# A change to a kernel

A Trainium2 kernel in raw Bass. Each change is traced through the code before it is run; then its result is given, and at the end why.

## The inputs

From the reference program:

~~~python
kernel_name = 'mk_perceiver_d2_seqx_r8_4eccc6'
~~~

The reference program's inputs, by name, type and shape:

~~~text
x: float32 [8, 32, 256]
ctx_2048: float32 [8, 512, 256]
mask_BxS2_bk0: bool [8, 512]
L0_attn_norm_w: float32 [256]
L0_attn_norm_b: float32 [256]
L0_attn_x_proj_w: float32 [256, 256]
L0_attn_dt_proj_w: float32 [256, 128]
L0_attn_dt_proj_b: float32 [256]
L0_attn_A_log: float32 [256, 64]
L0_attn_D_param: float32 [256]
L0_attn_out_proj_w: float32 [256, 256]
L0_ffn_gate_w: float32 [256, 64]
L0_ffn_bias: float32 [64]
L0_ffn_w_gate: float32 [64, 256, 96]
L0_ffn_w_up: float32 [64, 256, 96]
L0_ffn_w_down: float32 [64, 96, 256]
L0_ffn_ws_gate: float32 [256, 96]
L0_ffn_ws_up: float32 [256, 96]
L0_ffn_ws_down: float32 [96, 256]
L1_xattn_Wq: float32 [256, 256]
L1_xattn_bq: float32 [256]
L1_xattn_Wkv: float32 [256, 512]
L1_xattn_bkv: float32 [512]
L1_xattn_Wp: float32 [256, 256]
L1_xattn_bp: float32 [256]
L1_attn_W_in: float32 [1024, 256]
L1_attn_conv_w: float32 [512, 1, 4]
L1_attn_conv_b: float32 [512]
L1_attn_W_out: float32 [256, 512]
L1_attn_W_mlp1: float32 [1024, 256]
L1_attn_W_mlp2: float32 [256, 1024]
L1_ffn_gate_weight: float32 [16, 256]
L1_ffn_w_gate: float32 [16, 256, 176]
L1_ffn_w_up: float32 [16, 256, 176]
L1_ffn_w_down: float32 [16, 176, 256]
L1_ffn_ws_gate: float32 [256, 352]
L1_ffn_ws_up: float32 [256, 352]
L1_ffn_ws_down: float32 [352, 256]
~~~

## The kernel

This version passes the check below. Parts that the changes do not touch are left out, as marked.

~~~python
import concourse.bass as bass
from concourse import mybir
from contextlib import ExitStack
F32 = mybir.dt.float32
BF16 = mybir.dt.bfloat16
F16 = mybir.dt.float16
I32 = mybir.dt.int32
ALU = mybir.AluOpType
ACT = mybir.ActivationFunctionType
AX = mybir.AxisListType
ds = bass.ds
P = 128
B, L, D = 8, 32, 256
T = B * L
TC = T // P
KC = D // P
S = 512
NK = B * S
NKC = NK // P
LN_EPS = 1e-5
NEG = 1e30
# ... lines 22 to 37 left out
H, HD = 16, 16
# ... lines 39 to 43 left out
        self.eng, self.sem, self.n = eng, sem, 0
# ... lines 45 to 58 left out
    def vector(self, dve, step, out, in_, done=None, each=None):
# ... lines 60 to 86 left out
def transpose_tokens(nc, psum_bank, src, ident):
    out = psum_bank.rearrange("p (k t) -> p k t", k=KC)
    for t in range(TC):
        for k in range(KC):
            last = nc.tensor.transpose(out[:, k, t * P:(t + 1) * P], src[:, t, k * P:(k + 1) * P], ident[:, :])
    return last
def keep_warm(nc, g, bank, count, width=4):
    moving = g["onesb"][:, :].unsqueeze(1).to_broadcast([P, width, P])
    for _ in range(count):
        nc.tensor.matmul(bank[:, 0:width * P].rearrange("p (a b) -> p a b", a=width), g["identb"][:, :], moving,
                         start=True, stop=True)
def scope(nc):
    ctx = ExitStack()
    def sb(name, shape, dt=F32):
        return ctx.enter_context(nc.sbuf_tensor(name, shape, dt))
    def banks(name):
        return ctx.enter_context(nc.psum_tensor(name, [P, 8, 512], F32))
    def sem(name):
        return ctx.enter_context(nc.semaphore(name))
# ... lines 106 to 108 left out
    g["ident"] = sb("ident", [P, P])
# ... lines 110 to 112 left out
    g["before"] = sb("before_bf16", [P, P], BF16)
# ... lines 114 to 121 left out
def xattn0_stage(nc, d, g):
    ctx, sb, banks, sem = scope(nc)
    x, ident, identb = g["x"], g["ident"], g["identb"]
    with ctx:
# ... lines 126 to 139 left out
        ps = banks("a_psum")
# ... lines 141 to 157 left out
        with nc.Block() as block:
            @block.sync
            def _(sp):
                sp.dma_start(x[:, :, :], d["x"].rearrange("(t p) c -> p t c", p=P)).then_inc(g["x_in"], 16)
                sp.dma_start(mask_i[:, :, :], d["mask"]).then_inc(mask_in, 16)
                for t in range(TC):
                    half = slice(t * NK // TC, (t + 1) * NK // TC)
                    sp.dma_start(ctxT[:, :, half], d["ctxT"][:, :, half]).then_inc(ctxT_in[t], 16)
                for t in range(TC):
                    half = slice(t * NKC // TC, (t + 1) * NKC // TC)
                    sp.dma_start(ctxk[:, half, :], d["ctx"][:, half, :]).then_inc(ctx_in[t], 16)
# ... lines 169 to 208 left out
            def _(act):
                ln.scalar(act)
                act.wait_ge(xnT_psum, 1)
                nc.scalar.activation(xnT[:, :, :], ps[:, 7, :].rearrange("p (k t) -> p k t", k=KC),
                                     ACT.Copy).then_inc(xnT_ready, 1)
                for t in range(TC):
                    act.wait_ge(max_ready, t + 1)
                    nc.scalar.activation(ex[:, t, :], sc[:, t, :], ACT.Exp, bias=nmax[:, t:t + 1],
                                         accum_out=den[:, t:t + 1]).then_inc(exp_ready, 1)
                for t in range(TC):
                    act.wait_ge(expT_psum, t + 1)
                    nc.scalar.activation(exT[:, t, :, :], ps[:, 2 + t, :].rearrange("p (c q) -> p c q", q=P),
                                         ACT.Copy).then_inc(expT_ready, 1)
            @block.tensor
            def _(pe):
                pe.wait_ge(consts, 9)
                pe.wait_ge(xn_ready, 1)
                transpose_tokens(nc, ps[:, 7, :], xn, ident).then_inc(xnT_psum, 1)
# ... lines 227 to 250 left out
def scan_stage(nc, d, g):
    ctx, sb, banks, sem = scope(nc)
    x, ident = g["x"], g["ident"]
    DCH = D // P
    NT = 4
# ... lines 256 to 260 left out
    with ctx:
# ... lines 262 to 265 left out
        A = sb("b_A", [P, DCH, N])
# ... lines 267 to 283 left out
        ps = banks("b_psum")
# ... lines 285 to 288 left out
        w_in = sem("b_w_in")
# ... lines 290 to 319 left out
        out_psum = sem("b_out_psum")
# ... lines 321 to 333 left out
        with nc.Block() as block:
            @block.sync
            def _(sp):
                for dst, name in ((xpT, "xprojT"), (dtwT, "dtwT"), (cols, "cols0"), (A, "A_log"), (outwT, "outwT")):
                    sp.dma_start(dst[:], d[name]).then_inc(w_in, 16)
# ... lines 339 to 366 left out
            def _(dve):
# ... lines 368 to 371 left out
                dve.wait_ge(w_in, 80)
# ... lines 373 to 424 left out
                dve.wait_ge(out_psum, 1)
                step(nc.vector.tensor_tensor(x[:, :, :], x[:, :, :], ps[:, 6:8, 0:D], ALU.add))
            @block.scalar
            def _(act):
# ... lines 429 to 431 left out
                act.wait_ge(w_in, 80)
# ... lines 433 to 435 left out
                for k in range(DCH):
                    astep(nc.scalar.activation(sp_l[:, k, :], ps[:, 4, k * T:(k + 1) * T], ACT.Abs,
                                               bias=cols[:, 2, k:k + 1]))
                for k in range(DCH):
                    nc.scalar.activation(sp_e[:, k, :], sp_l[:, k, :], ACT.Exp, scale=-1.0).then_inc(spe_ready, 1)
# ... lines 441 to 445 left out
                def diagonal(n, t):
                    nc.scalar.activation(bdiag[t][:, n:n + 1, :], ident[:, :].unsqueeze(1), ACT.Copy,
                                         scale=bc[:, t, n:n + 1]).then_inc(act_diag_ready, 1)
# ... lines 449 to 453 left out
                def decay(c, n, m, s):
# ... lines 455 to 457 left out
                    for j in range(NT):
                        nc.scalar.activation(out[:, :, j, :, 1:L], src, ACT.Exp,
                                             scale=A[:, c, n * NT + j:n * NT + j + 1]).then_inc(dA_ready, 1)
                    for at in late[first + m * SPARE:first + (m + 1) * SPARE]:
                        diagonal(*at)
                    if m == TILES + UN:
                        act.wait_ge(y_psum, 1)
                        nc.scalar.activation(yT[:, 0, :], ps[:, 4, 0:T], ACT.Copy).then_inc(yT_ready, 1)
                tiles_of(decay)
            @block.tensor
            def _(pe):
# ... lines 469 to 471 left out
                transpose_tokens(nc, ps[:, 1, :], z, ident).then_inc(zT_psum, 1)
                keep_warm(nc, g, ps[:, 7, :], 13)
                pe.wait_ge(znT_ready, 1)
                pe.wait_ge(w_in, 80)
# ... lines 476 to 514 left out
                def project(c):
                    pe.wait_ge(yT_ready, c + 1)
                    for t in range(TC):
                        last = nc.tensor.matmul(ps[:, 6 + t, 0:D], yT[:, c, t * P:(t + 1) * P], outwT[:, c, :],
                                                start=(c == 0), stop=(c == DCH - 1))
                    return last
# ... lines 521 to 538 left out
                project(1).then_inc(out_psum, 1)
# ... lines 540 to 571 left out
PAIRS = GRP // 2
# ... lines 573 to 610 left out
def moe0_stage(nc, d, g):
    ctx, sb, banks, sem = scope(nc)
    x, ident = g["x"], g["ident"]
    XT, GU, AT, ST, OUT, ACC = range(6)
    with ctx:
# ... lines 616 to 628 left out
        back = [sb(f"c_back{s}", [P, PAIRS, T]) for s in range(3)]
# ... lines 630 to 643 left out
        r.bias = sb("c_bias", [P, E0])
# ... lines 645 to 651 left out
        ps = banks("c_psum")
# ... lines 653 to 657 left out
        out_psum = ps[:, OUT, :].rearrange("p (q c) -> p q c", q=PAIRS)
# ... lines 659 to 696 left out
        with nc.Block() as block:
            @block.sync
            def _(sp):
                sp.dma_start(gate_w[:, :, :], d["gatec"]).then_inc(small_in, 16)
                sp.dma_start(r.bias[:, :], d["bias0"]).then_inc(small_in, 16)
# ... lines 702 to 707 left out
            def _(pool):
                nc.gpsimd.memset(r.ext[:, :, E0:], NEG).then_inc(pads_ready, 1)
                nc.gpsimd.memset(r.gext[:, :, G0:], NEG).then_inc(pads_ready, 1)
# ... lines 711 to 717 left out
                nc.gpsimd.tensor_tensor(xr[:, :, :], xn[:, :, :], xp[0][:, :, :], ALU.subtract).then_inc(rest_ready, 1)
                pool.wait_ge(part_ready, 2)
                pool.wait_ge(rest_ready, 1)
                nc.gpsimd.tensor_tensor(xp[2][:, :, :], xr[:, :, :], xp[1][:, :, :], ALU.subtract).then_inc(part_ready, 1)
# ... lines 722 to 732 left out
            def _(dve):
# ... lines 734 to 762 left out
                def keep_back(grp):
# ... lines 764 to 766 left out
                    nc.vector.tensor_copy(back[grp % 3][:, :, :], st_psum).then_inc(back_ready, 1)
                def keep_out(grp):
# ... lines 769 to 771 left out
                    nc.vector.tensor_copy(out[grp % 2][:, :, :], out_psum).then_inc(out_ready, 1)
# ... lines 773 to 786 left out
            def _(act):
                ln.scalar(act)
                act.wait_ge(xnT_done, 1)
                nc.scalar.activation(xnT[:, :, :], ps[:, OUT, :].rearrange("p (k t) -> p k t", k=KC),
                                     ACT.Copy).then_inc(xnT_ready, 1)
                act.wait_ge(xn_ready, 1)
                nc.scalar.activation(xp[0][:, :, :], xn[:, :, :], ACT.Copy).then_inc(part_ready, 1)
# ... lines 794 to 801 left out
                nc.scalar.activation(xp[1][:, :, :], xr[:, :, :], ACT.Copy).then_inc(part_ready, 1)
                act.wait_ge(shared_aT_done, 1)
                nc.scalar.activation(shared_aT[:, :, :], at_psum, ACT.Copy).then_inc(shared_aT_ready, 1)
                act.wait_ge(pads_ready, 6)
                def keep_gathered(grp):
# ... lines 807 to 809 left out
                    nc.scalar.activation(xT[grp % 2][:, :, 0:SLOTS], xt_psum, ACT.Copy).then_inc(xT_ready, 1)
# ... lines 811 to 815 left out
                def keep_aT(grp):
# ... lines 817 to 819 left out
                    nc.scalar.activation(aT[grp % 2][:, :, :], at_psum, ACT.Copy).then_inc(aT_ready, 1)
# ... lines 821 to 828 left out
            def _(pe):
# ... lines 830 to 834 left out
                transpose_tokens(nc, ps[:, OUT, :], xn, ident).then_inc(xnT_done, 1)
# ... lines 836 to 864 left out
                    last = nc.tensor.matmul(count_psum[:, t, :], g["before"][:, :], r.selb[:, t, :], start=(t == 0), stop=True)
# ... lines 866 to 944 left out
def moe_stage(nc, d, g, moe):
    ctx, sb, banks, sem = scope(nc)
    x, ident = g["x"], g["ident"]
    nm = moe.name
# ... lines 949 to 952 left out
    with ctx:
# ... lines 954 to 972 left out
        ps = banks(nm + "_psum")
# ... lines 974 to 1006 left out
        with nc.Block() as block:
# ... lines 1008 to 1011 left out
            def _(pool):
                nc.gpsimd.memset(r.ext[:, :, experts:], NEG).then_inc(pads_ready, 1)
# ... lines 1014 to 1040 left out
            def _(act):
                ln.scalar(act)
                act.wait_ge(xnT_psum, 1)
                nc.scalar.activation(xnT[:, :, :], ps[:, 6, :].rearrange("p (k t) -> p k t", k=KC),
                                     ACT.Copy).then_inc(xnT_ready, 1)
                act.preload_act_table(ACT.Exp)
                act.wait_ge(max_ready, 1)
                nc.scalar.activation(r.scores[:, :, :], r.logit[:, :, :], ACT.Exp).then_inc(score_ready, 1)
# ... lines 1049 to 1068 left out
                def half(grp, s, t, q, i, end):
# ... lines 1070 to 1075 left out
            def _(pe):
                keep_warm(nc, g, ps[:, 7, :], 17)
                pe.wait_ge(xn_ready, 1)
                transpose_tokens(nc, ps[:, 6, :], xn, ident).then_inc(xnT_psum, 1)
# ... lines 1080 to 1118 left out
                def half(grp, s, t, q, i, end):
# ... lines 1120 to 1142 left out
    step(nc.vector.tensor_reduce(absmax, f3, AX.X, ALU.max, apply_absolute_value=True))
# ... lines 1144 to 1160 left out
def kv_stage(nc, d, g):
    ctx, sb, banks, sem = scope(nc)
    x, ident, identb = g["x"], g["ident"], g["identb"]
    STEPS = NKC // KPS
    KEYS = KPS * P
    with ctx:
# ... lines 1167 to 1190 left out
        ps = banks("k_psum")
# ... lines 1192 to 1197 left out
        w_in = sem("k_w_in")
# ... lines 1199 to 1227 left out
        with nc.Block() as block:
            @block.sync
            def _(sp):
                sp.dma_start(bkv[:, :], d["bkv"]).then_inc(bias_in, 16)
                for dst, name in ((wq, "wq"), (bq, "bq"), (wkv, "wkv")):
                    sp.dma_start(dst[:], d[name]).then_inc(w_in, 16)
# ... lines 1234 to 1244 left out
            def _(dve):
# ... lines 1246 to 1249 left out
                dve.wait_ge(w_in, 48)
                step(nc.vector.tensor_scalar(bq[:, :], bq[:, :], HD ** -0.5, None, ALU.mult))
                dve.wait_ge(q_psum, 1)
                step(nc.vector.scalar_tensor_tensor(qf[:, :, :], ps[:, 5, :].rearrange("p (t c) -> p t c", t=TC), HD ** -0.5,
                                                    bq[:, :].unsqueeze(1).to_broadcast([P, TC, D]), ALU.mult, ALU.add))
# ... lines 1255 to 1261 left out
                def quantize_keys(m, s, i, more):
                    step.n = m * CH + lead
                    k4 = psum_kv(s, 0).rearrange("p c (h e) -> p c h e", e=HD)
                    i3 = ki[:, :, :].rearrange("p c (h e) -> p (c h) e", e=HD)
                    i4 = ki[:, :, :].rearrange("p c (h e) -> p c h e", e=HD)
# ... lines 1267 to 1269 left out
                    step(nc.vector.tensor_reduce(am4, k4, AX.X, ALU.max, apply_absolute_value=True))
                    step(nc.vector.tensor_scalar(sc[:, :], am[:, :], 1.0 / 127.0, 1e-8, ALU.mult, ALU.max))
                    step(nc.vector.reciprocal(rs[:, :], sc[:, :]))
                    nc.vector.tensor_tensor(i4, k4, rs4.unsqueeze(3).to_broadcast([P, KPS, H, HD]), ALU.mult).then_inc(k_read, 1)
                    dve.wait_ge(k_read, m + 3)
                    step(nc.vector.tensor_scalar(i3, i3, ROUND, ROUND, ALU.add, ALU.subtract))
                    dve.wait_ge(rest_ready, m + 1)
                    nc.vector.tensor_tensor(kq[s][:, :, :].rearrange("p c (h e) -> p (c h) e", e=HD), i3,
                                            sc[:, :].unsqueeze(2).to_broadcast([P, KPS * H, HD]), ALU.mult).then_inc(kq_ready, 1)
                    if isinstance(m, int) and m == STEPS - 1:
# ... lines 1280 to 1282 left out
                        nc.vector.tensor_tensor(rest[s][:, :, :], kq[s][:, :, :], parts[s][:, 0],
                                                ALU.subtract).then_inc(rest_ready, 1)
# ... lines 1285 to 1287 left out
                        nc.vector.tensor_tensor(parts[s][:, 2], rest[s][:, :, :], parts[s][:, 1],
                                                ALU.subtract).then_inc(part2_ready, 1)
                    dve.wait_ge(v_read, m + 3)
                    dve.wait_ge(vmax_ready, m + 1)
                    step(nc.vector.tensor_reduce(vstep[:, :], v[:, ds(m * KPS, KPS), :].rearrange("p c n -> p n c"), AX.X,
# ... lines 1293 to 1299 left out
            def _(pool):
                nc.gpsimd.memset(bias_rows[:, :], 0.0).then_inc(bias_ready, 1)
                pool.wait_ge(bias_in, 16)
                for q in range(K_PARTS - 1):
                    pool.wait_ge(bias_ready, 2 + 2 * q)
                    nc.gpsimd.tensor_tensor(bias_rest[q][:, :], ([bkv] + bias_rest)[q][:, :], bias_part[q][:, :],
                                            ALU.subtract).then_inc(bias_ready, 1)
                pool.sem_inc(rest_ready, 2)
                def split(m, s, i, more):
# ... lines 1309 to 1311 left out
                    nc.gpsimd.tensor_tensor(rest[s][:, :, :], kq[s][:, :, :], parts[s][:, 0], ALU.subtract).then_inc(rest_ready, 1)
                    pool.wait_ge(part1_ready, m + 1)
                    nc.gpsimd.tensor_tensor(parts[s][:, 2], rest[s][:, :, :], parts[s][:, 1], ALU.subtract).then_inc(part2_ready, 1)
                all_steps(pool, split)
            @block.scalar
            def _(act):
# ... lines 1318 to 1320 left out
                nc.scalar.activation(bias_part[0][:, :], bkv[:, :], ACT.Copy).then_inc(bias_ready, 1)
                for q in range(1, K_PARTS):
                    act.wait_ge(bias_ready, 1 + 2 * q)
                    nc.scalar.activation(bias_part[q][:, :], bias_rest[q - 1][:, :], ACT.Copy).then_inc(bias_ready, 1)
                    if q == 1:
                        act.wait_ge(xnT_psum, 1)
                        nc.scalar.activation(xnT[:, :, :], ps[:, 4, :].rearrange("p (k t) -> p k t", k=KC),
                                             ACT.Copy).then_inc(xnT_ready, 1)
                act.wait_ge(bias_ready, 2 * K_PARTS)
                for q in range(K_PARTS):
                    row = slice(32 * q, 32 * q + 1)
                    nc.scalar.activation(bias_rows[row, :], bias_part[q][row, :], ACT.Copy).then_inc(bias_ready, 1)
                act.preload_act_table(ACT.Copy)
                act.sem_inc(kT_ready, 2)
                act.sem_inc(v_read, 2)
                def copy_values(m, s):
                    act.wait_ge(kv_psum, m + 1)
                    nc.scalar.activation(v[:, ds(m * KPS, KPS), :], psum_kv(s, 1), ACT.Copy).then_inc(v_read, 1)
                def copy_turned(m, s, i):
                    act.wait_ge(kT_psum, m + 3)
                    act.wait_ge(kT_stored[s], i * 16 + 16)
                    nc.scalar.activation(kT[s][:, :, :], psT[s], ACT.Copy).then_inc(kT_ready, 1)
# ... lines 1343 to 1345 left out
                def split(m, s, i, more):
                    act.wait_ge(kq_ready, m + 1)
                    act.wait_ge(kT_psum, m + 1)
                    nc.scalar.activation(parts[s][:, 0], kq[s][:, :, :], ACT.Copy).then_inc(part0_ready, 1)
# ... lines 1350 to 1356 left out
                    nc.scalar.activation(parts[s][:, 1], rest[s][:, :, :], ACT.Copy).then_inc(part1_ready, 1)
# ... lines 1358 to 1366 left out
            def _(pe):
                pe.sem_inc(kT_psum, 2)
                keep_warm(nc, g, ps[:, 7, :], 10)
                pe.wait_ge(xn_ready, 1)
                transpose_tokens(nc, ps[:, 4, :], xn, ident).then_inc(xnT_psum, 1)
                pe.wait_ge(xnT_ready, 1)
                pe.wait_ge(w_in, 48)
# ... lines 1374 to 1378 left out
                def project(m, s, i):
                    pe.wait_ge(cT_in[s], i * 16 + 16)
                    pe.wait_ge(k_read, m + 1)
                    pe.wait_ge(v_read, m + 1)
                    for part in range(2):
                        cols = slice(part * D, (part + 1) * D)
                        for j in range(KPS):
                            for k in range(KC):
                                nc.tensor.matmul(psum_kv(s, part)[:, j, :], cT[s][:, k, j * P:(j + 1) * P], wkv[:, k, cols],
                                                 start=(k == 0), stop=False)
                            last = nc.tensor.matmul(psum_kv(s, part)[:, j, :], g["onesb"][0:K_PARTS * 32, :],
                                                    bias_rows[:, cols], start=False, stop=True)
                    last.then_inc(kv_psum, 1)
                def turn(m, s, i, more):
                    if more:
                        project(m + 2, s, i + 1)
                    else:
                        pe.wait_ge(k_read, STEPS + 1)
                        keep_warm(nc, g, ps[:, 0, :], 12 if s == 0 else 6)
# ... lines 1398 to 1406 left out
                for s in range(2):
                    project(s, s, 0)
                all_steps(pe, turn)
LOG255 = 5.541263545158426
HALF_ULP_ONE = 1024.0
def xattn1_stage(nc, d, g):
    ctx, sb, banks, sem = scope(nc)
    x, ident, identb = g["x"], g["ident"], g["identb"]
    QT = 4
    QUARTER = NK // QT
    CPQ = QUARTER // P
    APH = TC * QT
    HPB = 4
    LOADED = 16 * len(PRODUCTS)
    BY_DMA = (0,)
    BY_PE = tuple(j for j in range(APH) if j // QT not in BY_DMA)
    EVEN = tuple(j for j in BY_PE if j % 2 == 0)
    ODD = tuple(j for j in BY_PE if j % 2 == 1)
    RING = tuple(j for j in BY_PE if j < 2) + ("values",) + tuple(j for j in BY_PE if j >= 2)
    TURN_BANK = 6
    with ctx:
        wp = sb("d_wp", [P, KC, D])
        bp = sb("d_bp", [P, D])
        spent = g["w0_early"][:, :, :].rearrange("p s f -> p (s f)")
        qs = g["qs"]
        qT = sb("d_qT", [P, H, T], BF16)
        kst = [sb(f"d_kst{s}", [QROWS, NK], BF16) for s in range(2)]
        ident16 = sb("d_ident_f16", [P, P], F16)
# ... lines 1435 to 1441 stand in the diff
        e = [sb(f"d_e{j}", [P, QUARTER])[:, :] for j in range(4)] \
            + [spent[:, j * QUARTER:(j + 1) * QUARTER] for j in range(4)]
        r = [sb(f"d_rounded{t}", [P, NK], F16) for t in range(TC)]
        pT = [sb(f"d_probsT{s}", [P, TC, NKC, P], F16) for s in range(2)]
        unlift = sb("d_minus_1024", [P, P], F16)
        vall = sb("d_v_absmax", [P, D])
        sv = sb("d_v_scale", [P, D])
        rsv = sb("d_v_rscale", [P, D])
# ... lines 1450 to 1455 stand in the diff
        flatb = flat.bitcast(BF16)
        chain = sem("d_dve_chain")
        w_in = sem("d_w_in")
        k_in = [sem(f"d_k_in{s}") for s in range(2)]
        ident_ready = sem("d_ident_ready")
        qT_psum = sem("d_qT_psum")
        qTa_ready = sem("d_qTa_ready")
        qTv_ready = sem("d_qTv_ready")
        scores_ready = sem("d_scores_ready")
        nm_ready = sem("d_nm_ready")
        mb_ready = sem("d_mb_ready")
        e_ready = sem("d_e_ready")
        lift_ready = sem("d_lift_ready")
        r_ready = sem("d_r_ready")
        turn_psum = sem("d_turn_psum")
        turned_in = [sem(f"d_turned_in{t}") for t in range(TC)]
        even_copied = sem("d_even_copied")
        odd_copied = sem("d_odd_copied")
        av_done = sem("d_av_done")
        vall_ready = sem("d_vall_ready")
        rsv_ready = sem("d_rsv_ready")
        vhf_ready = sem("d_vhf_ready")
        vh_ready = sem("d_vh_ready")
# ... lines 1479 to 1485 stand in the diff
        def rounds(body):
            for m in range(H + 2):
                body(m)
        def quarter(m, j):
            slot = (m * APH + j) % 3
# ... lines 1491 to 1495 left out
        def head_cols(h):
            return slice(h * HD, (h + 1) * HD)
        def tile_of(a, j):
            t, f = j // QT, j % QT
            return a[t][:, f * QUARTER:(f + 1) * QUARTER]
        with nc.Block() as block:
            @block.sync
            def _(sp):
                for s in range(2):
                    sp.wait_ge(g["kT_stored"][s], 16 * (NKC // KPS // 2 + 1))
                parts = d["kT_scratch"].rearrange("(q c) n -> q c n", q=K_PARTS)
                def load_keys(row, s):
                    for j, (_, pk) in enumerate(PRODUCTS):
                        sp.dma_start(kst[s][j:QROWS:len(PRODUCTS), :], parts[pk, row:row + HD, :]).then_inc(k_in[s], 16)
                for s in range(2):
                    load_keys(s * HD, s)
                for dst, name in ((wp, "wp"), (bp, "bp")):
# ... lines 1513 to 1522 stand in the diff
                    if m + 2 < H:
                        sp.wait_ge(scores_ready, m * APH + APH)
                        load_keys((m + 2) * HD, m % 2)
                    if 1 in BY_DMA:
                        turn_unit(m, 1)
            @block.gpsimd
            def _(pool):
                nc.gpsimd.partition_all_reduce(vall[:, :], g["vam"][:, :], P, RMAX).then_inc(vall_ready, 1)
                nc.gpsimd.memset(unlift[:, :], -HALF_ULP_ONE).then_inc(ident_ready, 1)
                pool.wait_ge(rsv_ready, 1)
                def scale_values(m, s):
                    cols = slice(m * HD, (m + 1) * HD)
                    if m >= 2:
                        pool.wait_ge(vh_ready, m - 1)
                    nc.gpsimd.tensor_tensor(vhf[s][:, :, :], g["v"][:, :, cols],
                                            rsv[:, cols].unsqueeze(1).to_broadcast([P, NKC, HD]), ALU.mult).then_inc(vhf_ready, 1)
                def round_head(m, s):
# ... lines 1540 to 1551 stand in the diff
                    round_head(m, m % 2)
            @block.vector
# ... lines 1554 to 1561 stand in the diff
                                          flatb[0:QROWS, b * HPB * T:(b + 1) * HPB * T]
                                          .rearrange("p (h t) -> p h t", h=HPB)).then_inc(qTv_ready, 1)
                def value_scale():
                    dve.wait_ge(vall_ready, 1)
                    step(nc.vector.tensor_scalar(sv[:, :], vall[:, :], 1.0 / 127.0, 1e-8, ALU.mult, ALU.max))
                    nc.vector.reciprocal(rsv[:, :], sv[:, :]).then_inc(rsv_ready, 1)
                def search(m, j):
                    t, f = j // QT, j % QT
                    dve.wait_ge(scores_ready, m * APH + (j + 1))
                    nc.vector.tensor_reduce(nm[:, t, m:m + 1, f:f + 1], quarter(m, j).unsqueeze(1), AX.X, ALU.max,
# ... lines 1572 to 1579 stand in the diff
                    if 3 <= m < H + 2:
                        dve.wait_ge(av_done, m)
                    nc.vector.tensor_scalar(pT[1 - m % 2][:, t, f * CPQ:(f + 1) * CPQ, :].rearrange("p c q -> p (c q)"),
                                            turn_tile(m, j), -HALF_ULP_ONE, None, ALU.add).then_inc(even_copied, 1)
                def finish(m):
                    dve.wait_ge(av_done, m + 1)
                    nc.vector.tensor_copy(o[:, :, head_cols(m - 2)], ps[:, turn_bank(m, "values"), 0:TC * HD]
                                          .rearrange("p (t e) -> p t e", t=TC)).then_inc(o_ready, 1)
                def round_values(m):
                    s = m % 2
                    dve.wait_ge(vhf_ready, m + 1)
                    if 2 <= m < H:
# ... lines 1592 to 1598 stand in the diff
                        if m == 0 and j == 2:
                            value_scale()
                        if j in EVEN and 1 <= m < H + 1:
# ... lines 1602 to 1626 stand in the diff
                for b in (0, 2):
                    act.wait_ge(qT_psum, b + 1)
                    nc.scalar.activation(qT[0:QROWS, b * HPB:(b + 1) * HPB, :],
                                         flatb[0:QROWS, b * HPB * T:(b + 1) * HPB * T]
                                         .rearrange("p (h t) -> p h t", h=HPB), ACT.Copy).then_inc(qTa_ready, 1)
                def exps(m, j):
                    t, f = j // QT, j % QT
                    act.wait_ge(nm_ready, m * APH + (j + 1))
                    if 1 <= m < H:
                        act.wait_ge(r_ready, m * APH + (j + 1 - APH))
                    nc.scalar.activation(e[j].unsqueeze(1), quarter(m, j).unsqueeze(1), ACT.Exp, bias=nm[:, t, m:m + 1, f],
                                         accum_out=zp[:, t, m:m + 1, f]).then_inc(e_ready, 1)
                    if f == QT - 1:
                        act.wait_ge(mb_ready, m * TC + (t + 1))
                        nc.scalar.activation(lift[t][:, :].unsqueeze(1), nm[:, t, m:m + 1, :], ACT.Exp, scale=-1.0,
                                             bias=mb[:, t, m:m + 1, QT - 1]).then_inc(lift_ready, 1)
                def copy_odd(m, j):
                    t, f = j // QT, j % QT
                    act.wait_ge(turn_psum, m * len(BY_PE) + (BY_PE.index(j) + 1 - len(BY_PE)))
                    if 3 <= m < H + 2:
# ... lines 1647 to 1664 stand in the diff
                    for t in range(TC):
                        q = hd * TC + t
                        last = nc.tensor.transpose(flatb[0:QROWS, q * P:(q + 1) * P], qs[:, t, hd, 0:QROWS], identb[:, :])
                    if hd % HPB == HPB - 1:
                        last.then_inc(qT_psum, 1)
                pe.sem_inc(av_done, 2)
# ... lines 1671 to 1673 left out
                def scores(m, j):
                    t, f = j // QT, j % QT
                    if j == 0:
                        pe.wait_ge(k_in[m % 2], (m // 2 + 1) * LOADED)
                    if 1 <= m < H or j >= 3:
                        pe.wait_ge(e_ready, m * APH + (j - 2))
# ... lines 1680 to 1684 left out
                def bank_free(m, use):
                    at = m * len(RING) + RING.index(use) - 2
                    while at >= 0:
                        back, before = at // len(RING), RING[at % len(RING)]
                        if before == "values" and back >= 2:
                            pe.wait_ge(o_ready, back - 1)
                            return
                        if before != "values" and 1 <= back <= H:
                            copied, some = ((even_copied, EVEN), (odd_copied, ODD))[before % 2]
                            pe.wait_ge(copied, (back - 1) * len(some) + some.index(before) + 1)
# ... lines 1695 to 1701 stand in the diff
                                                   ident16[:, :])
                    last.then_inc(turn_psum, 1)
                def values(m, t):
                    out = ps[:, turn_bank(m, "values"), t * HD:(t + 1) * HD]
                    if t == 0:
# ... lines 1707 to 1713 stand in the diff
                    for b in range(NKC):
                        last = nc.tensor.matmul(out, pT[m % 2][:, t, b, :], vh[m % 2][:, b, :], start=(b == 0),
                                                stop=(b == NKC - 1 and t not in BY_DMA))
                        if t in BY_DMA:
                            last = nc.tensor.matmul(out, unlift[:, :], vh[m % 2][:, b, :], start=False, stop=(b == NKC - 1))
                    if t == TC - 1:
                        last.then_inc(av_done, 1)
                def tensor_head(m):
                    for j in range(APH):
                        if m < H:
                            scores(m, j)
                        if j == 2 and 2 <= m < H + 2:
                            values(m, 1)
                        if j in BY_PE and 1 <= m < H + 1:
# ... lines 1728 to 1744 stand in the diff
    step(nc.vector.reciprocal(ss[:, :, 1], ss[:, :, 1]))
    step(nc.vector.tensor_scalar(ss[:, :, 1], ss[:, :, 1], D ** 0.5, None, ALU.mult))
    nc.vector.tensor_tensor(out[:, :, :], in_[:, :, :], ss[:, :, 1:2].to_broadcast([P, TC, D]), ALU.mult).then_inc(done, 1)
def conv_stage(nc, d, g):
    ctx, sb, banks, sem = scope(nc)
    x, ident = g["x"], g["ident"]
    EC = INNER // P
    MC = MLP // P
    with ctx:
        w_in = g["w_inT"]
# ... lines 1755 to 1770 left out
        ps = banks("e_psum")
# ... lines 1772 to 1785 left out
        out_psum = sem("e_out_psum")
# ... lines 1787 to 1791 left out
        with nc.Block() as block:
# ... lines 1793 to 1800 left out
            def _(dve):
# ... lines 1802 to 1825 left out
                dve.wait_ge(out_psum, 1)
# ... lines 1827 to 1837 left out
            def _(act):
                def root(in_, count):
                    for t in range(TC):
                        act.wait_ge(y_ready, (count - 1) * TC + t + 1)
                        nc.scalar.activation(sq[:, t, :], in_[:, t, :], ACT.Square, accum_out=ss[:, t, 0:1]).then_inc(ss_ready, 1)
                    act.wait_ge(ss_ready, count * TC)
                    nc.scalar.activation(ss[:, :, 1], ss[:, :, 0], ACT.Sqrt).then_inc(root_ready, 1)
                def copy_hT(dst, count):
                    act.wait_ge(hT_psum, count)
                    nc.scalar.activation(dst[:, :, :], ps[:, 6 + count - 1, :].rearrange("p (k t) -> p k t", k=KC),
                                         ACT.Copy).then_inc(hT_ready, 1)
# ... lines 1849 to 1863 left out
            def _(pe):
                keep_warm(nc, g, ps[:, 5, :], 28)
                pe.wait_ge(hn_ready, 1)
                transpose_tokens(nc, ps[:, 6, :], hn, ident).then_inc(hT_psum, 1)
                keep_warm(nc, g, ps[:, 5, :], 3)
                pe.wait_ge(hT_ready, 1)
                pe.wait_ge(g["w_inT_in"], 16)
                for c in range(2 * EC):
                    for k in range(KC):
                        last = nc.tensor.matmul(xz(c), w_in[:, k, c * P:(c + 1) * P], hT[:, k, :], start=(k == 0),
# ... lines 1874 to 1876 left out
                keep_warm(nc, g, ps[:, 5, :], 12)
# ... lines 1878 to 1883 left out
                last.then_inc(out_psum, 1)
                keep_warm(nc, g, ps[:, 6, :], 12)
                pe.wait_ge(hn_ready, 2)
                transpose_tokens(nc, ps[:, 7, :], hn, ident).then_inc(hT_psum, 1)
                keep_warm(nc, g, ps[:, 6, :], 3)
# ... lines 1889 to 1902 left out
    ctx, sb, banks, sem = scope(nc)
# ... lines 1904 to 1911 left out
    ctx, sb, banks, sem = scope(nc)
# ... lines 1913 to 1925 left out
def kernel(**inputs):
# ... lines 1927 to 1929 left out
    def rows(a):
# ... lines 1931 to 1934 left out
    ctxt = i["ctx_2048"].reshape(NK, D)
# ... lines 1936 to 1966 left out
    arrays |= {
# ... lines 1968 to 1975 left out
        "bq": rows(i["L1_xattn_bq"]),
        "wp": chunks(i["L1_xattn_Wp"]),
        "bp": rows(i["L1_xattn_bp"]),
# ... lines 1979 to 1981 left out
        "bkv": rows(i["L1_xattn_bkv"]),
# ... lines 1983 to 1999 left out
~~~

## The check

Each version is built for the chip and then run in the instruction-level simulator with its race detector on. The run must end, and the outputs must be finite and agree with the reference within bounds. A version can fail by a data race, a semaphore race, a deadlock, NaN or inf, wrong values, a read of memory that it has not written, or a refusal by the build. The simulator fills memory that was never written with NaN and refuses most reads of bytes that still belong to an earlier tile. The race detector takes semaphore waits and drains, with what follows from them, as order. Queue order serves between TensorE's matmuls and transposes, except in the row-tile case below; on another engine it does not order a compute instruction's write after an earlier compute instruction's read, whatever the distance. It also counts as data races, when nothing orders them, two engines on one PSUM bank and 32-partition quadrant, reads included; two matmuls from different row tiles of one tiling mode into one bank and quadrant; and two Pool instructions in which different Q7 cores both read or both write the same 16 partitions, the cores being counted from each operand's start partition. A wait on an engine's compute instruction covers its earlier compute instructions. Most reads of SBUF or PSUM bytes last written under another tensor's name are refused, padding included.

## Change 1, to the kernel above

~~~diff
--- before.py
+++ after.py
@@ -1435,7 +1435,7 @@
         nm = sb("d_nmax", [P, TC, H, QT])
         zp = sb("d_zpart", [P, TC, H, QT])
         mb = sb("d_mm_log255", [P, TC, H, QT])
-        log255 = sb("d_log255", [P, QT])
+        raised = sb("d_nmax_raised", [P, QT])
         rz = sb("d_rz", [P, TC, H])
         dm = sb("d_dm", [P, TC, H, QT])
         lift = [sb(f"d_lift{t}", [P, QT]) for t in range(TC)]
@@ -1450,6 +1450,7 @@
         vhf = [sb(f"d_vh_scaled{s}", [P, NKC, HD]) for s in range(2)]
         vh = [sb(f"d_vh{s}", [P, NKC, HD], F16) for s in range(2)]
         o = sb("d_o", [P, TC, D])
+        back = sb("d_back_scale", [P, TC, D])
         oT = sb("d_oT", [P, KC, T])
         ps = banks("d_psum")
         flat = ps[:, :, :].rearrange("p a b -> p (a b)")
@@ -1479,7 +1480,10 @@
         o_ready = sem("d_o_ready")
         dm_ready = sem("d_dm_ready")
         de_ready = sem("d_de_ready")
+        z_ready = sem("d_z_ready")
         o_scaled = sem("d_o_scaled")
+        r_vector = sem("d_r_vector")
+        r_scalar = sem("d_r_scalar")
         oT_psum = sem("d_oT_psum")
         oT_ready = sem("d_oT_ready")
         out_psum = sem("d_out_psum")
@@ -1513,10 +1517,12 @@
                     sp.dma_start(dst[:], d[name]).then_inc(w_in, 16)
                 sp.dma_start(g["w_inT"][:, :, :], d["w_inT"]).then_inc(g["w_inT_in"], 16)
                 def turn_unit(m, t):
-                    sp.wait_ge(r_ready, m * APH + (t + 1) * QT)
                     if m >= 2:
                         sp.wait_ge(av_done, m + 1)
-                    sp.dma_start_transpose(pT[m % 2][:, t, :, :], r[t][:, :]).then_inc(turned_in[t], 16)
+                    for u in range(2):
+                        sp.wait_ge(r_ready, m * APH + t * QT + (u + 1) * QT // 2)
+                        sp.dma_start_transpose(pT[m % 2][:, t, u * NKC // 2:(u + 1) * NKC // 2, :],
+                                               r[t][:, u * NK // 2:(u + 1) * NK // 2]).then_inc(turned_in[t], 16)
                 for m in range(H):
                     if 0 in BY_DMA:
                         turn_unit(m, 0)
@@ -1540,12 +1546,14 @@
                     scale_values(m, s)
                     for j in range(APH):
                         t, f = j // QT, j % QT
+                        if m == H - 1 and j in (APH - 2, APH - 1):
+                            continue
                         pool.wait_ge(lift_ready, m * TC + (t + 1))
                         pool.wait_ge(e_ready, m * APH + (j + 1))
                         if m >= 1 and j in BY_PE:
                             pool.wait_ge(turn_psum, (m - 1) * len(BY_PE) + BY_PE.index(j) + 1)
-                        elif m >= 1 and f == 0:
-                            pool.wait_ge(turned_in[t], m * 16)
+                        elif m >= 1 and f % 2 == 0:
+                            pool.wait_ge(turned_in[t], m * 32 - 16 + f // 2 * 16)
                         nc.gpsimd.tensor_scalar(tile_of(r, j), e[j], lift[t][:, f:f + 1], HALF_ULP_ONE, ALU.mult,
                                                 ALU.add).then_inc(r_ready, 1)
                 for m in range(H):
@@ -1554,8 +1562,6 @@
             def _(dve):
                 step = Steps(dve, chain)
                 nc.vector.tensor_copy(ident16[:, :], identb[:, :]).then_inc(ident_ready, 1)
-                step(nc.vector.memset(log255[:, 0:QT - 1], 0.0))
-                step(nc.vector.memset(log255[:, QT - 1:QT], LOG255))
                 for b in (1, 3):
                     dve.wait_ge(qT_psum, b + 1)
                     nc.vector.tensor_copy(qT[0:QROWS, b * HPB:(b + 1) * HPB, :],
@@ -1572,8 +1578,8 @@
                                             negate=True).then_inc(nm_ready, 1)
                     if f == QT - 1:
                         dve.wait_ge(nm_ready, m * APH + (j + 1))
-                        nc.vector.tensor_tensor_scan(mb[:, t, m, :], nm[:, t, m, :], log255[:, :], NEG, ALU.min,
-                                                     ALU.add).then_inc(mb_ready, 1)
+                        nc.vector.tensor_scalar(raised[:, :], nm[:, t, m, :], LOG255, NEG, ALU.add, ALU.min,
+                                                accum_out=mb[:, t, m, QT - 1:QT]).then_inc(mb_ready, 1)
                 def copy_even(m, j):
                     t, f = j // QT, j % QT
                     dve.wait_ge(turn_psum, m * len(BY_PE) + (BY_PE.index(j) + 1 - len(BY_PE)))
@@ -1592,7 +1598,34 @@
                         dve.wait_ge(av_done, m + 1)
                     nc.vector.tensor_scalar(vh[s][:, :, :], vhf[s][:, :, :], ROUND, ROUND, ALU.add, ALU.subtract)\
                       .then_inc(vh_ready, 1)
+                def scale_back(half):
+                    rows = slice(0, (H - 1) * HD) if half == 0 else head_cols(H - 1)
+                    return nc.vector.tensor_tensor(o[:, :, rows], o[:, :, rows], back[:, :, rows], ALU.mult)
+                def round_last():
+                    dve.wait_ge(mb_ready, H * TC)
+                    nc.vector.tensor_tensor(dm[:, :, :, :], mb[:, :, :, QT - 1:QT].to_broadcast([P, TC, H, QT]), nm[:, :, :, :],
+                                            ALU.subtract).then_inc(dm_ready, 1)
+                    j = APH - 2
+                    dve.wait_ge(lift_ready, H * TC)
+                    dve.wait_ge(e_ready, H * APH)
+                    dve.wait_ge(turn_psum, (H - 1) * len(BY_PE))
+                    nc.vector.tensor_scalar(tile_of(r, j), e[j], lift[1][:, QT - 2:QT - 1], HALF_ULP_ONE, ALU.mult,
+                                            ALU.add).then_inc(r_vector, 1)
+                def sum_up():
+                    dve.wait_ge(de_ready, 1)
+                    step(nc.vector.tensor_tensor(zp[:, :, :, :], zp[:, :, :, :], dm[:, :, :, :], ALU.mult))
+                    step(nc.vector.tensor_reduce(rz[:, :, :], zp[:, :, :, :], AX.X, ALU.add))
+                    step(nc.vector.reciprocal(rz[:, :, :], rz[:, :, :]))
+                    step(nc.vector.tensor_tensor(back[:, :, :].rearrange("p t (h e) -> p t h e", e=HD),
+                                                 sv[:, :].rearrange("p (h e) -> p h e", e=HD).unsqueeze(1).to_broadcast([P, TC, H, HD]),
+                                                 rz[:, :, :].unsqueeze(3).to_broadcast([P, TC, H, HD]), ALU.mult))
                 def vector_head(m):
+                    if m == H:
+                        round_last()
+                    if m == H + 1:
+                        sum_up()
+                        dve.wait_ge(o_ready, H - 1)
+                        scale_back(0).then_inc(o_scaled, 1)
                     for j in range(APH):
                         if m < H:
                             search(m, j)
@@ -1602,25 +1635,15 @@
                             copy_even(m, j)
                         if j == 2 and 2 <= m < H + 2:
                             finish(m)
-                        if j == 5 and m < H:
+                        if j == APH - 1 and m < H:
                             round_values(m)
                 rounds(vector_head)
-                nc.vector.tensor_tensor(dm[:, :, :, :], mb[:, :, :, QT - 1:QT].to_broadcast([P, TC, H, QT]), nm[:, :, :, :],
-                                        ALU.subtract).then_inc(dm_ready, 1)
-                dve.wait_ge(de_ready, 1)
-                dve.wait_ge(e_ready, APH * H)
-                step(nc.vector.tensor_tensor(zp[:, :, :, :], zp[:, :, :, :], dm[:, :, :, :], ALU.mult))
-                step(nc.vector.tensor_reduce(rz[:, :, :], zp[:, :, :, :], AX.X, ALU.add))
-                step(nc.vector.reciprocal(rz[:, :, :], rz[:, :, :]))
                 dve.wait_ge(o_ready, H)
-                o4 = o[:, :, :].rearrange("p t (h e) -> p t h e", e=HD)
-                step(nc.vector.tensor_tensor(o4, o4, rz[:, :, :].unsqueeze(3).to_broadcast([P, TC, H, HD]), ALU.mult))
-                nc.vector.tensor_tensor(o[:, :, :], o[:, :, :], sv[:, :].unsqueeze(1).to_broadcast([P, TC, D]),
-                                        ALU.mult).then_inc(o_scaled, 1)
+                scale_back(1).then_inc(o_scaled, 1)
                 dve.wait_ge(w_in, 32)
                 step(nc.vector.tensor_tensor(x[:, :, :], x[:, :, :], bp[:, :].unsqueeze(1).to_broadcast([P, TC, D]), ALU.add))
                 dve.wait_ge(out_psum, 1)
-                step(nc.vector.tensor_tensor(x[:, :, :], x[:, :, :], ps[:, 1, :].rearrange("p (t c) -> p t c", t=TC), ALU.add))
+                step(nc.vector.tensor_tensor(x[:, :, :], x[:, :, :], ps[:, 1:1 + TC, 0:D], ALU.add))
             @block.scalar
             def _(act):
                 act.preload_act_table(ACT.Exp)
@@ -1647,18 +1670,29 @@
                         act.wait_ge(av_done, m)
                     nc.scalar.activation(pT[1 - m % 2][:, t, f * CPQ:(f + 1) * CPQ, :].rearrange("p c q -> p (c q)"),
                                          turn_tile(m, j), ACT.Copy, bias=-HALF_ULP_ONE).then_inc(odd_copied, 1)
+                def round_last():
+                    j = APH - 1
+                    act.wait_ge(lift_ready, H * TC)
+                    act.wait_ge(e_ready, H * APH)
+                    act.wait_ge(turn_psum, (H - 1) * len(BY_PE))
+                    nc.scalar.activation(tile_of(r, j).unsqueeze(1), e[j].unsqueeze(1), ACT.Copy, bias=HALF_ULP_ONE,
+                                         scale=lift[1][:, QT - 1:QT]).then_inc(r_scalar, 1)
+                    act.wait_ge(dm_ready, 1)
+                    nc.scalar.activation(dm[:, :, :, :], dm[:, :, :, :], ACT.Exp).then_inc(de_ready, 1)
+                def keep_oT(k):
+                    act.wait_ge(oT_psum, k + 1)
+                    nc.scalar.activation(oT[:, k, :], ps[:, 0, k * T:(k + 1) * T], ACT.Copy).then_inc(oT_ready, 1)
                 def scalar_head(m):
+                    if m == H:
+                        round_last()
                     for j in range(APH):
                         if j in ODD and 1 <= m < H + 1:
                             copy_odd(m, j)
                         if m < H:
                             exps(m, j)
                 rounds(scalar_head)
-                act.wait_ge(dm_ready, 1)
-                nc.scalar.activation(dm[:, :, :, :], dm[:, :, :, :], ACT.Exp).then_inc(de_ready, 1)
-                act.wait_ge(oT_psum, 1)
-                nc.scalar.activation(oT[:, :, :], ps[:, 0, :].rearrange("p (k t) -> p k t", k=KC),
-                                     ACT.Copy).then_inc(oT_ready, 1)
+                for k in range(KC):
+                    keep_oT(k)
             @block.tensor
             def _(pe):
                 for hd in range(H):
@@ -1695,7 +1729,12 @@
                             return
                         at -= 2
                 def turn(m, j):
-                    pe.wait_ge(r_ready, m * APH + (j + 1 - APH))
+                    if m == H and j == APH - 2:
+                        pe.wait_ge(r_vector, 1)
+                    elif m == H and j == APH - 1:
+                        pe.wait_ge(r_scalar, 1)
+                    else:
+                        pe.wait_ge(r_ready, m * APH + (j + 1 - APH))
                     bank_free(m, j)
                     for b in range(CPQ):
                         last = nc.tensor.transpose(turn_tile(m, j)[:, b * P:(b + 1) * P], tile_of(r, j)[:, b * P:(b + 1) * P],
@@ -1707,7 +1746,7 @@
                         bank_free(m, "values")
                         pe.wait_ge(vh_ready, m - 1)
                     if t in BY_DMA:
-                        pe.wait_ge(turned_in[t], m * 16 - 16)
+                        pe.wait_ge(turned_in[t], m * 32 - 32)
                     else:
                         pe.wait_ge(even_copied, m * len(EVEN) - len(EVEN))
                         pe.wait_ge(odd_copied, m * len(ODD) - len(ODD))
@@ -1728,17 +1767,23 @@
                             turn(m, j)
                         if j == 1 and 2 <= m < H + 2:
                             values(m, 0)
+                def turn_out(k):
+                    pe.wait_ge(o_scaled, k + 1)
+                    for t in range(TC):
+                        last = nc.tensor.transpose(ps[:, 0, k * T + t * P:k * T + (t + 1) * P], o[:, t, k * P:(k + 1) * P], ident[:, :])
+                    last.then_inc(oT_psum, 1)
+                def project(k):
+                    pe.wait_ge(oT_ready, k + 1)
+                    for t in range(TC):
+                        last = nc.tensor.matmul(ps[:, 1 + t, 0:D], oT[:, k, t * P:(t + 1) * P], wp[:, k, :],
+                                                start=(k == 0), stop=(k == KC - 1))
+                    return last
                 rounds(tensor_head)
-                keep_warm(nc, g, ps[:, 2, :], 3)
-                pe.wait_ge(o_scaled, 1)
-                transpose_tokens(nc, ps[:, 0, :], o, ident).then_inc(oT_psum, 1)
-                keep_warm(nc, g, ps[:, 2, :], 2)
-                pe.wait_ge(oT_ready, 1)
-                for t in range(TC):
-                    for k in range(KC):
-                        last = nc.tensor.matmul(ps[:, 1, t * D:(t + 1) * D], oT[:, k, t * P:(t + 1) * P], wp[:, k, :],
-                                                start=(k == 0), stop=(k == KC - 1))
-                last.then_inc(out_psum, 1)
+                pe.wait_ge(w_in, 32)
+                turn_out(0)
+                turn_out(1)
+                project(0)
+                project(1).then_inc(out_psum, 1)
 def rms_norm(nc, dve, step, out, in_, ss, root_ready, count, done):
     dve.wait_ge(root_ready, count)
     step(nc.vector.tensor_scalar(ss[:, :, 1], ss[:, :, 1], 1e-12, None, ALU.max))
~~~

### Trace

1. The diff in order.
 - `log255` goes and `raised` [P,4] comes. `back` [P,2,256] and the semaphores `z_ready` (never used below), `r_vector` and `r_scalar` are added.
 - `turn_unit` issues two half transposes per round, each adding 16 to `turned_in[t]`.
 - Pool skips j=6,7 at m=15, and its `turned_in` waits change.
 - The two memsets of `log255` go. The scan into `mb` becomes a `tensor_scalar` with `accum_out`.
 - Vector gains `round_last`, `sum_up` and `scale_back`. `round_values` moves to j=7, and the tail shrinks.
 - Scalar gains `round_last` and `keep_oT(k)`.
 - PE's `turn` gets other waits for the last two units, and `values` waits `m * 32 - 32`.
 - The output projection is split by k into `turn_out` and `project`, on banks 0, 1 and 2. `keep_warm` goes.

2. Constants: TC=2, KC=2, T=256, NK=4096, NKC=32, APH=8, QT=4, H=16. `BY_DMA = (0,)`, so BY_PE is j=4..7, EVEN is 4,6 and ODD is 5,7.

3. Is the new `mb` value the same? The scan kept min(state, nm) and added LOG255 only in the last column, so column 3 held min(nm)+LOG255. The new form adds LOG255, takes min with 1e30, and accumulates into column 3. If the accumulator folds with the second operation, the value is equal. The Trainium skill does not say which operation folds. The readers, `mb[:, t, m:m + 1, QT - 1]` and `mb[:, :, :, QT - 1:QT]`, touch only column 3, so columns 0..2 staying unwritten harms nothing. `raised` is rewritten each time, but `dve.wait_ge(nm_ready, ...)` waits for a later Vector instruction than the previous write, which covers it.

4. The half transposes: u=0 writes `pT[..][:, 0, 0:16, :]` from `r[0][:, 0:2048]`, u=1 writes 16:32 from 2048:4096. The `r_ready` waits are 8m+2 and 8m+4, matching Pool's order j=0,1,2,3. Shapes and dtype stay legal: f16, 128 partitions.

5. Who waits on `turned_in[0]`? Each round adds 32.
 - PE at m waits 32m-32, the total through round m-2: at m=2 this is 32 and at m=17 it is 512, the grand total.
 - Pool at f=0 waits `m * 32 - 16`: 16 at m=1, 240 at m=8, 464 at m=15.
 - Pool at f=2 waits 32m, the full total of the rounds before.

6. Can the wait for 16 at m=1 be met by another increment than that of u=0 of round 0? SP issues u=0 after `r_ready` 2 and u=1 after `r_ready` 4. Between them stands only `sp.wait_ge(r_ready, ...)`, with no wait on `turned_in`. Pool gave `r_ready` 4 in round 0, before its wait in round 1, so both transposes may be in flight when Pool waits for 16. Each adds 16 to the same semaphore.

7. Does the issue order on SP help? The Trainium skill's DMA page states that completion is not FIFO per issuing engine, and that with two DMAs in flight on one semaphore a wait for the first's count can pass on the second's increments. Thus u=1 can meet Pool's 16 while u=0 still reads `r[0][:, 0:2048]`. Pool then writes `tile_of(r, 0)` over it. The old code had one DMA per round, and the next was issued only after `r_ready` values that Pool gave after waiting for the earlier one, so no two overlapped. The ambiguity recurs at 48, 80 and on to 464. This is a semaphore race, first met in round 1.

8. Do counts elsewhere hang? With Pool skipping two units, `r_ready` ends at 126. PE at m=16 waits 125 (j=4) and 126 (j=5), then `r_vector` and `r_scalar`. SP's last wait is 120+4. Vector's `round_last` at m=16 waits `lift_ready` 32, `e_ready` 128 and `turn_psum` 15*4=60, all produced in rounds through 15. Scalar waits `dm_ready`, which Vector sends before its other waits in `round_last`. No cycle appears.

9. `sum_up` at m=17 waits `de_ready`, whose Scalar instruction follows all `exps`, so `zp` is covered, which closes the removed `e_ready` wait. `sv` was written through `step` long before. `scale_back(0)` takes columns 0..239 after `o_ready` 15, while `finish(17)` writes 240..255, disjoint. `turn_out(0)` reads columns 0..127 after `o_scaled` 1, and `turn_out(1)` reads 128..255 after 2. These columns agree.

10. Bank 0 at the tail: `turn_out(0)` writes `ps[:, 0, 0:256]` and increments `oT_psum`. Scalar's `keep_oT(0)` then reads that half. PE goes on to `turn_out(1)`, which waits only `pe.wait_ge(o_scaled, 2)` and writes `ps[:, 0, 256:512]`. `o_scaled` 2 comes from Vector after `finish(17)`, which knows nothing of Scalar's copy. Is there any wait on `oT_ready` between? `project(0)`, which has it, is issued after `turn_out(1)`. Hence PE's write and Scalar's read of bank 0, all quadrants, are unordered. The Trainium skill's PSUM page counts disjoint columns of one bank as a collision. This is a data race too, but at the end of the stage.

11. Other places: `project` accumulates t=0 in bank 1 and t=1 in bank 2, each group in its own bank with `start` at k=0, and Vector reads `ps[:, 1:3, 0:256]` after `out_psum`. Moving `round_values` to j=7 keeps its waits; PE's `vh_ready` need comes two rounds later. Scalar's `round_last` uses Copy with a pointer scale, as `diagonal` does, and an immediate bias.

12. Two faults stand. The shared `turned_in` wait is reached in the second round and holds on every schedule that the ordering allows; the bank 0 overlap comes only after all rounds. The operands seem legal, so no refusal is expected earlier. The forecast is a semaphore race on `turned_in[0]`, with the bank 0 data race behind it as the alternative first report.

Verdict before the run: it fails with a semaphore race (chance of passing: 4 in 100).

### Result

The version failed with a semaphore race.

~~~text
SemaphoreRace: Pool (I-3553) waits for semaphore $241 d_turned_in0 >= 16, which can be met by SP (I-3344) (incremented it to 16) and also by SP (I-3346) (incremented it to 32): on hardware the wait may pass after either.
~~~

## Trying a fix

Steps 5 to 7 found this fault: Pool's wait for 16 at m=1 on `d_turned_in0` is raised by both half transposes, SP I-3344 and I-3346. Each half needs its own semaphore. The slip of step 10 in bank 0 is mended as well.

~~~diff
--- before.py
+++ after.py
@@ -1470,5 +1470,5 @@
         r_ready = sem("d_r_ready")
         turn_psum = sem("d_turn_psum")
-        turned_in = [sem(f"d_turned_in{t}") for t in range(TC)]
+        turned_in = {t: [sem(f"d_turned_in{t}_{u}") for u in range(2)] for t in BY_DMA}
         even_copied = sem("d_even_copied")
         odd_copied = sem("d_odd_copied")
@@ -1523,5 +1523,5 @@
                         sp.wait_ge(r_ready, m * APH + t * QT + (u + 1) * QT // 2)
                         sp.dma_start_transpose(pT[m % 2][:, t, u * NKC // 2:(u + 1) * NKC // 2, :],
-                                               r[t][:, u * NK // 2:(u + 1) * NK // 2]).then_inc(turned_in[t], 16)
+                                               r[t][:, u * NK // 2:(u + 1) * NK // 2]).then_inc(turned_in[t][u], 16)
                 for m in range(H):
                     if 0 in BY_DMA:
@@ -1554,5 +1554,5 @@
                             pool.wait_ge(turn_psum, (m - 1) * len(BY_PE) + BY_PE.index(j) + 1)
                         elif m >= 1 and f % 2 == 0:
-                            pool.wait_ge(turned_in[t], m * 32 - 16 + f // 2 * 16)
+                            pool.wait_ge(turned_in[t][f // 2], m * 16)
                         nc.gpsimd.tensor_scalar(tile_of(r, j), e[j], lift[t][:, f:f + 1], HALF_ULP_ONE, ALU.mult,
                                                 ALU.add).then_inc(r_ready, 1)
@@ -1747,5 +1747,6 @@
                         pe.wait_ge(vh_ready, m - 1)
                     if t in BY_DMA:
-                        pe.wait_ge(turned_in[t], m * 32 - 32)
+                        for u in range(2):
+                            pe.wait_ge(turned_in[t][u], m * 16 - 16)
                     else:
                         pe.wait_ge(even_copied, m * len(EVEN) - len(EVEN))
@@ -1782,6 +1783,6 @@
                 pe.wait_ge(w_in, 32)
                 turn_out(0)
+                project(0)
                 turn_out(1)
-                project(0)
                 project(1).then_inc(out_psum, 1)
 def rms_norm(nc, dve, step, out, in_, ss, root_ready, count, done):
~~~

Each half now adds 16 per round to its own semaphore, and its next DMA needs an `r_ready` count that Pool gives only after waiting for the previous 16. PE's waits for 16m-16 count rounds through m-2 on both halves. Still two semaphores, since only t=0 is in `BY_DMA`. `project(0)` waits for `keep_oT(0)` before `turn_out(1)` writes bank 0. The remaining risks are the accumulator's fold into `mb` and left-out lines that name `turned_in`. Chance of passing: 84 in 100.

The patched version passed the check.

The patched version passed, which bears out the count per half; it was not run on a chip. The patch cures the fault and keeps both half transposes. The reorder of `turn_out(1)` and `project(0)` was not run alone, so it is not proven. It gives up the overlap of `turn_out(1)` with `keep_oT(0)`; a separate bank for k=1 would be another place to mend.

## Why change 1 failed

The rule is the one that step 7 cites: two DMAs in flight must not share one semaphore if a wait counts only the first. A DMA's increment that a wait on an earlier DMA did not count is safe only when it is ordered after that wait or after the increments the wait counted; the second half's is ordered after neither. On a chip Pool may overwrite `r[0][:, 0:1024]` while the first half still reads it. Before the change one transpose per round, issued after Pool's wait for the earlier one, protected these lines.

The trace in hindsight. The forecast was right, and steps 6 and 7 decided it. The second fault, step 10's overlap in bank 0, was not run to a report; in the patched version `project(0)`, with its wait on `oT_ready`, stands before `turn_out(1)`. Step 3 left open which operation the accumulator folds with; the patched version keeps that line and passes, which supports the value in the simulator only.

To carry over. When one DMA is split into several that share a semaphore, check each wait for a partial count: unless the next DMA is issued after that wait, or after the increments it counted have landed, a later DMA's increments can meet it, so give each part in flight its own semaphore, or wait for the full count of all the parts.
